# A change to a kernel

A Trainium2 kernel in Tile for eight cores. Each change is traced through the code before it is run; then its result is given, and at the end why.

## The inputs

From the reference program:

~~~python
kernel_name = 'mk_decoder_preln_d1_seqx_r4_25435a'
~~~

The reference program's inputs, by name, type and shape, before any split over the cores:

~~~text
x: bfloat16 [8, 512, 256]
ctx_1024: bfloat16 [8, 64, 256]
L0_attn_Wq: bfloat16 [256, 256]
L0_attn_bq: bfloat16 [256]
L0_attn_Wk: bfloat16 [256, 256]
L0_attn_bk: bfloat16 [256]
L0_attn_Wv: bfloat16 [256, 256]
L0_attn_bv: bfloat16 [256]
L0_attn_Wo: bfloat16 [256, 256]
L0_xattn_ln_gamma: bfloat16 [256]
L0_xattn_ln_beta: bfloat16 [256]
L0_xattn_w_q: bfloat16 [256, 1024]
L0_xattn_w_kv: bfloat16 [256, 2048]
L0_xattn_w_out: bfloat16 [1024, 256]
L0_xattn_b_out: bfloat16 [256]
L0_xattn_gate: bfloat16 [1]
L0_ffn_proj: bfloat16 [256, 16]
L0_ffn_C1: bfloat16 [16, 128]
L0_ffn_Win1: bfloat16 [257, 128]
L0_ffn_Wout1: bfloat16 [1024, 128]
L0_ffn_C2: bfloat16 [16, 128]
L0_ffn_Win2: bfloat16 [1025, 128]
L0_ffn_Wout2: bfloat16 [256, 128]
~~~

## The kernel

This version passes the check below.

~~~python
import numpy as np
import ml_dtypes
import concourse.bass as bass
import concourse.tile as tile
from concourse import mybir
from concourse.kernels.custom_comms.mesh import tile_mesh_allgather_device
BF = mybir.dt.bfloat16
F32 = mybir.dt.float32
AF = mybir.ActivationFunctionType
OP = mybir.AluOpType
AX = mybir.AxisListType
def input_shard_spec():
    b = ("core_a", "core_b", "hbm")
    return {"x": (b, None, None), "ctx_1024": (b, None, None)}
def _consts():
    bf = ml_dtypes.bfloat16
    ident = np.eye(128, dtype=np.float32)
    blk = np.zeros((128, 8, 16), np.float32)
    for hp in range(8):
        blk[:64, hp, 2 * hp] = 1.0
        blk[64:, hp, 2 * hp + 1] = 1.0
    sel = np.zeros((128, 8, 128), np.float32)
    for h in range(16):
        sel[h, h // 2, (h % 2) * 64 : (h % 2) * 64 + 64] = 1.0
    mrow = np.zeros((128, 8), np.float32)
    mrow[127, 0:4] = -4.0e9
    mrow[0, 4:8] = -4.0e9
    cb = np.concatenate([ident, mrow, blk.reshape(128, 128), sel.reshape(128, 1024)], axis=1).astype(bf)
    invk = np.tile(1.0 / np.arange(1, 17, dtype=np.float32), (128, 1))
    kv = np.tile(np.arange(1, 17, dtype=np.float32), (128, 1))
    m32 = np.ones((128, 32), np.float32)
    m32[:, 0] = 0.0
    m32[:, 16] = 0.0
    cf = np.concatenate([invk, kv, m32], axis=1).astype(np.float32)
    return cb, cf
def kernel(tc, ins, outs):
    nc = tc.nc
    V, S, G, T, SP = nc.vector, nc.scalar, nc.gpsimd, nc.tensor, nc.sync
    x_in = ins["x"]
    out = outs[0]
    cb_np, cf_np = _consts()
    cb_d = nc.inline_tensor(cb_np, name="cb_c")
    cf_d = nc.inline_tensor(cf_np, name="cf_c")
    from contextlib import ExitStack
    with ExitStack() as es:
        cp = es.enter_context(tc.tile_pool(name="const", bufs=1))
        wp = es.enter_context(tc.tile_pool(name="work", bufs=2))
        ps = es.enter_context(tc.tile_pool(name="ps", bufs=2, space=bass.MemoryType.PSUM))
        pools = [es.enter_context(tc.tile_pool(name=f"pm{k}", bufs=1, space=bass.MemoryType.PSUM)) for k in range(4)]
        def const(shape, dt, name):
            return cp.tile(shape, dt, name=name)
        def slot():
            return ps.tile([128, 1024], F32, name="slot")
        turn = [0]
        banks = [(1, 2, 3)]
        def misc(shape, dt=F32, k=None):
            if k is None:
                turn[0] += 1
                k = banks[0][turn[0] % len(banks[0])]
            return pools[k].tile(list(shape), dt, name=f"misc{k}")
        x_sb = const([128, 4, 256], BF, "x_sb")
        xv = x_in[0].rearrange("(i p) e -> p i e", p=128)
        cb = const([128, 136 + 128 + 1024], BF, "cb")
        cf = const([128, 64], F32, "cf")
        wqk = const([128, 2, 2, 256], BF, "wqk")
        rows = const([128, 128], BF, "rows")
        rows2 = const([128, 128], BF, "rows2")
        wv = const([128, 2, 256], BF, "wv")
        wo = const([128, 2, 256], BF, "wo")
        bvb = const([128, 256], BF, "bvb")
        ctx = const([64, 256], BF, "ctx")
        wkv = const([128, 2, 2048], BF, "wkv")
        wxq = const([128, 2, 1024], BF, "wxq")
        wxo = const([128, 8, 256], BF, "wxo")
        gb = const([128, 257], BF, "gb")
        proj = const([128, 2, 16], BF, "proj")
        c12 = const([16, 2, 128], BF, "c12")
        win1 = const([128, 2, 128], BF, "win1")
        wout1 = const([128, 8, 128], BF, "wout1")
        win2 = const([128, 8, 128], BF, "win2")
        wout2 = const([128, 2, 128], BF, "wout2")
        wqkT = const([128, 2, 2, 16, 32], BF, "wqkT")
        Vs = const([128, 4, 16, 17], BF, "Vs")
        kvbd = const([128, 2, 8, 128], BF, "kvbd")
        def two(n):
            return ins[n].rearrange("(a p) e -> p a e", p=128)
        V.memset(rows[:], 0.0)
        V.memset(wqkT[:], 0.0)
        V.memset(rows2[:], 0.0)
        V.memset(Vs[:, :, :, 16:17], 1.0)
        qbd = [const([128, 4, 4, 128], BF, f"qbd{k}") for k in range(3)]
        G.memset(qbd[0][:], 0.0)
        rv = rows.rearrange("p (j d) -> p j d", j=4)
        SP.dma_start(out=x_sb[:, 0:2, :], in_=xv[:, 0:2, :])
        S.dma_start(out=cb[:, 0:136], in_=cb_d[:, 0:136])
        SP.dma_start(out=x_sb[:, 2:4, :], in_=xv[:, 2:4, :])
        S.dma_start(out=wqk[:, 1], in_=two("L0_attn_Wk"))
        S.preload_act_table_set("natural_log_exp_and_others")
        SP.dma_start(out=rv[0:4, :, 0:16], in_=ins["L0_attn_bq"].rearrange("(g j d) -> g j d", g=4, j=4))
        SP.dma_start(out=rv[4:8, :, 0:16], in_=ins["L0_attn_bk"].rearrange("(g j d) -> g j d", g=4, j=4))
        SP.dma_start(out=wqk[:, 0], in_=two("L0_attn_Wq"))
        SP.dma_start(out=wv[:], in_=two("L0_attn_Wv"))
        G.dma_start(out=bvb[:], in_=ins["L0_attn_bv"][:].unsqueeze(0).broadcast_to([128, 256]))
        G.dma_start(out=cf[:], in_=cf_d[:, :])
        SP.dma_start(out=wo[:], in_=two("L0_attn_Wo"))
        SP.dma_start(out=ctx[:], in_=ins["ctx_1024"][0])
        SP.dma_start(out=wkv[:], in_=two("L0_xattn_w_kv"))
        SP.dma_start(out=wxq[:], in_=two("L0_xattn_w_q"))
        SP.dma_start(out=wxo[:], in_=two("L0_xattn_w_out"))
        G.memset(qbd[1][:], 0.0)
        G.memset(kvbd[:, 0], 0.0)
        G.memset(kvbd[:, 1], 0.0)
        G.dma_start(out=rows2[0:2, :], in_=ins["L0_xattn_ln_gamma"].rearrange("(a p) -> a p", a=2))
        G.dma_start(out=rows2[2:4, :], in_=ins["L0_xattn_ln_beta"].rearrange("(a p) -> a p", a=2))
        G.dma_start(out=rows2[4:5, :], in_=ins["L0_ffn_Win1"][256:257, :])
        G.dma_start(out=rows2[5:6, :], in_=ins["L0_ffn_Win2"][1024:1025, :])
        G.dma_start(out=gb[:, 0:256], in_=ins["L0_xattn_b_out"][:].unsqueeze(0).broadcast_to([128, 256]))
        G.dma_start(out=gb[:, 256:257], in_=ins["L0_xattn_gate"][:].unsqueeze(0).broadcast_to([128, 1]))
        G.dma_start(out=cb[:, 136:], in_=cb_d[:, 136:])
        G.memset(qbd[2][:], 0.0)
        SP.dma_start(out=proj[:], in_=two("L0_ffn_proj"))
        SP.dma_start(out=c12[:, 0, :], in_=ins["L0_ffn_C1"][:, :])
        SP.dma_start(out=c12[:, 1, :], in_=ins["L0_ffn_C2"][:, :])
        SP.dma_start(out=win1[:], in_=ins["L0_ffn_Win1"][0:256, :].rearrange("(a p) r -> p a r", p=128))
        SP.dma_start(out=wout1[:], in_=two("L0_ffn_Wout1"))
        SP.dma_start(out=win2[:], in_=ins["L0_ffn_Win2"][0:1024, :].rearrange("(a p) r -> p a r", p=128))
        SP.dma_start(out=wout2[:], in_=two("L0_ffn_Wout2"))
        ident = cb[:, 0:128]
        mrow = cb[:, 128:136]
        blk = cb[:, 136:264].rearrange("p (a c) -> p a c", a=8)
        sel = cb[:, 264:].rearrange("p (a c) -> p a c", a=8)
        invk = cf[:, 0:16]
        kvec = cf[:, 16:32]
        m32 = cf[:, 32:64]
        _eps = {}
        def epsc(v):
            if v not in _eps:
                t = const([128, 1], F32, f"eps{len(_eps)}")
                V.memset(t[:], v)
                _eps[v] = t
            return _eps[v][:]
        for v in (1e-5, 1e-10, float(-np.log(2.0))):
            epsc(v)
        def stats(src, n, name, eps, scale=1.0, lnb=0.0):
            st = wp.tile([128, n, 6], F32, name=name + "st")
            mv = wp.tile([128, n, 2], F32, name=name + "mv")
            for i, s in enumerate(src):
                V.bn_stats(st[:, i, :], s)
                V.bn_aggr(mv[:, i, :], st[:, i, :])
            lr = wp.tile([128, n], F32, name=name + "lr")
            r = wp.tile([128, n], F32, name=name + "r")
            S.activation(lr[:], mv[:, :, 1], AF.Ln, bias=epsc(eps), scale=scale)
            S.activation(r[:], lr[:], AF.Exp, scale=-0.5, bias=lnb)
            return mv, r
        xnT = const([128, 2, 512], BF, "xnT")
        cols = const([128, 8], F32, "cols")
        ms = tc.manual_schedule(engines={mybir.EngineType.PE, mybir.EngineType.Activation, mybir.EngineType.DVE})
        ms.__enter__()
        def wTp(w, ec, k):
            p = misc([128, 256], BF, k=k)
            for fc in range(2):
                T.transpose(p[:, fc * 128 : fc * 128 + 128], wqk[:, w, fc, ec * 128 : ec * 128 + 128], ident)
            return p
        def wTc(w, ec, p):
            S.copy(wqkT[:, w, ec, :, 0:16], p.rearrange("p (h d) -> p h d", h=16))
        def xnp(h, mv0, r0):
            p = misc([128, 2, 256], BF, k=2 + h)
            for i in range(2):
                xn = wp.tile([128, 256], BF, name="xn", bufs=4)
                V.tensor_scalar(xn[:], x_sb[:, 2 * h + i, :], mv0[:, i, 0:1], r0[:, i : i + 1], op0=OP.subtract, op1=OP.mult)
                for ec in range(2):
                    T.transpose(p[:, ec, i * 128 : i * 128 + 128], xn[:, ec * 128 : ec * 128 + 128], ident)
            return p
        a0 = stats([x_sb[:, i, :] for i in range(2)], 2, "ln0", 1e-5)
        w0 = wTp(1, 0, 0)
        w1 = wTp(1, 1, 1)
        wTc(1, 0, w0)
        a1 = stats([x_sb[:, 2 + i, :] for i in range(2)], 2, "ln0", 1e-5)
        p0 = xnp(0, *a0)
        p1 = xnp(1, *a1)
        wTc(1, 1, w1)
        V.tensor_copy(xnT[:, :, 0:256], p0[:])
        V.tensor_copy(xnT[:, :, 256:512], p1[:])
        w0 = wTp(0, 0, 0)
        w1 = wTp(0, 1, 1)
        wTc(0, 0, w0)
        wTc(0, 1, w1)
        pr = misc([128, 8], BF, k=2)
        T.transpose(pr[:], rows[0:8, :], ident[0:8, 0:8])
        V.tensor_copy(cols[:], pr[:])
        QT = const([128, 4, 4, 128], BF, "QT")
        KT = const([128, 4, 512], BF, "KT")
        def kproj(g, eng):
            p = misc([128, 512])
            for ec in range(2):
                T.matmul(p[:, 0:512], lhsT=wqkT[:, 1, ec, 4 * g : 4 * g + 4, :].rearrange("p h d -> p (h d)"), rhs=xnT[:, ec, :], start=ec == 0, stop=ec == 1)
            if eng == 0:
                S.activation(KT[:, g, :], p[:, 0:512], AF.Identity, bias=cols[:, 4 + g : 5 + g])
            else:
                V.tensor_scalar(KT[:, g, :], p[:, 0:512], cols[:, 4 + g : 5 + g], None, op0=OP.add)
        def qproj(i):
            p = misc([128, 512])
            for g in range(4):
                for ec in range(2):
                    T.matmul(p[:, g * 128 : g * 128 + 128], lhsT=wqkT[:, 0, ec, 4 * g : 4 * g + 4, :].rearrange("p h d -> p (h d)"), rhs=xnT[:, ec, i * 128 : i * 128 + 128], start=ec == 0, stop=ec == 1)
            if i == 0:
                for j in range(4):
                    V.tensor_scalar(qbd[0][32 * j : 32 * j + 32, 0, j, :], p[32 * j : 32 * j + 32, 0:128], cols[32 * j : 32 * j + 32, 0:1], None, op0=OP.add)
            V.tensor_tensor(QT[:, i], p[:, 0:512].rearrange("p (g q) -> p g q", g=4), cols[:, 0:4].unsqueeze(2).broadcast_to([128, 4, 128]), op=OP.add)
            for ga, gb_ in ((1, 2), (2, 4)) if i == 0 else ((0, 4),):
                for j in range(4):
                    G.tensor_copy(qbd[i % 3][32 * j : 32 * j + 32, ga:gb_, j, :], QT[32 * j : 32 * j + 32, i, ga:gb_, :])
        kproj(0, 0)
        qproj(0)
        ms.__exit__(None, None, None)
        def transp4(src, dst):
            p = misc([128, 2, 256], BF)
            for ec in range(2):
                for fc in range(2):
                    T.transpose(p[:, ec, fc * 128 : fc * 128 + 128], src[:, fc, ec * 128 : ec * 128 + 128], ident)
            V.tensor_copy(dst, p[:])
        wvT = const([128, 2, 256], BF, "wvT")
        def vproj():
            transp4(wv, wvT[:])
            for kt in range(4):
                p = misc([128, 256])
                for ec in range(2):
                    T.matmul(p[:], lhsT=xnT[:, ec, kt * 128 : kt * 128 + 128], rhs=wvT[:, ec, :], start=ec == 0, stop=ec == 1)
                V.tensor_tensor(Vs[:, kt, :, 0:16], p.rearrange("p (h d) -> p h d", h=16), bvb.rearrange("p (h d) -> p h d", h=16), op=OP.add)
        atts = {}
        sa_exp = []
        def sa(i):
            att = wp.tile([128, 256], BF, name="att", bufs=4)
            atts[i] = att
            o = misc([128, 16, 17], k=i)
            pend = []
            def pv(g, Ps):
                for j in range(4):
                    for kt in range(4):
                        T.matmul(o[:, 4 * g + j, :], lhsT=Ps[kt // 2][:, kt % 2, j, :], rhs=Vs[:, kt, 4 * g + j, :], start=kt == 0, stop=kt == 3)
                if g == 3:
                    r = wp.tile([128, 16], F32, name="sar")
                    V.reciprocal(r[:], o[:, :, 16])
                    V.tensor_tensor(
                        att.rearrange("p (j d) -> p j d", j=16),
                        o[:, :, 0:16],
                        r[:].unsqueeze(2).broadcast_to([128, 16, 16]),
                        op=OP.mult,
                    )
            for u in range(8):
                g, kh = u // 2, u % 2
                sl = slot()
                for k2 in range(2):
                    kt = 2 * kh + k2
                    mk = 0 if (i == 0 and kt == 3) else 4 if (i == 3 and kt == 0) else None
                    T.matmul(sl[:, k2 * 512 : k2 * 512 + 512], lhsT=KT[:, g, kt * 128 : kt * 128 + 128], rhs=qbd[i % 3][:, g].rearrange("p j q -> p (j q)"), start=True, stop=mk is None)
                    if mk is not None:
                        q = 0 if mk == 0 else 127
                        T.matmul(sl[:, k2 * 512 : k2 * 512 + 512].rearrange("p (j q) -> p j q", j=4)[:, :, q : q + 1], lhsT=ident, rhs=mrow[:, mk : mk + 4], start=False, stop=True)
                P = wp.tile([128, 2, 4, 128], BF, name="P", bufs=6)
                sa_exp.append(S.activation(P.rearrange("p a b c -> p (a b c)"), sl[:], AF.Exp, scale=0.25))
                if kh == 0 and g > 0:
                    pv(g - 1, pend)
                    pend = []
                pend.append(P)
                yield u
            pv(3, pend)
        woT = const([128, 2, 256], BF, "woT")
        Gm = const([128, 2, 1024], BF, "Gm")
        U = const([128, 8, 256], BF, "U")
        wout1T = const([128, 1024], BF, "wout1T")
        wout2T = const([128, 256], BF, "wout2T")
        bt = const([1, 256], BF, "bt")
        ones1 = const([1, 128], BF, "ones1")
        V.memset(ones1[:], 1.0)
        cols2 = const([128, 6], F32, "cols2")
        def precompute():
            transp4(wo, woT[:])
            ctxT = const([128, 2, 64], BF, "ctxT")
            p = misc([128, 2, 64], BF)
            for ec in range(2):
                T.transpose(p[:, ec, :], ctx[:, ec * 128 : ec * 128 + 128], ident[0:64, 0:64])
            V.tensor_copy(ctxT[:], p[:])
            yield
            for w in range(2):
                p = misc([128, 8, 64])
                for hp in range(8):
                    for ec in range(2):
                        T.matmul(p[:, hp, :], lhsT=wkv[:, ec, w * 1024 + hp * 128 : w * 1024 + hp * 128 + 128], rhs=ctxT[:, ec, :], start=ec == 0, stop=ec == 1)
                for a in range(2):
                    V.tensor_copy(kvbd[64 * a : 64 * a + 64, w, :, 64 * a : 64 * a + 64], p[64 * a : 64 * a + 64])
                yield
            wxqT = const([128, 8, 256], BF, "wxqT")
            for q in range(2):
                p = misc([128, 4, 256], BF)
                for h4 in range(4):
                    for ec in range(2):
                        hp = 4 * q + h4
                        T.transpose(p[:, h4, ec * 128 : ec * 128 + 128], wxq[:, ec, hp * 128 : hp * 128 + 128], ident)
                V.tensor_copy(wxqT[:, 4 * q : 4 * q + 4, :], p[:])
            yield
            for ec in range(2):
                for q in range(2):
                    p = misc([128, 4, 128])
                    for h4 in range(4):
                        hp = 4 * q + h4
                        T.matmul(p[:, h4, :], lhsT=wxqT[:, hp, ec * 128 : ec * 128 + 128], rhs=kvbd[:, 0, hp, :], start=True, stop=True)
                    V.tensor_copy(Gm[:, ec, q * 512 : q * 512 + 512], p.rearrange("p a b -> p (a b)"))
                yield
            e2 = const([128, 1], F32, "e2")
            th = const([128, 1], F32, "th")
            with tc.issue_after(sa_exp[-1].ins):
                S.activation(e2[:], gb[:, 256:257], AF.Exp, scale=2.0)
            V.tensor_scalar(e2[:], e2[:], 1.0, None, op0=OP.add)
            V.reciprocal(e2[:], e2[:])
            V.tensor_scalar(th[:], e2[:], -2.0, 1.0, op0=OP.mult, op1=OP.add)
            G.tensor_scalar(bt[:], gb[0:1, 0:256], th[0:1, :], None, op0=OP.mult)
            for q in range(4):
                p = misc([128, 2, 256])
                for h2 in range(2):
                    T.matmul(p[:, h2, :], lhsT=kvbd[:, 1, 2 * q + h2, :], rhs=wxo[:, 2 * q + h2, :], start=True, stop=True)
                V.tensor_scalar(U[:, 2 * q : 2 * q + 2, :], p[:], th[:], None, op0=OP.mult)
                if q % 2:
                    yield
            pr = misc([128, 6], BF)
            T.transpose(pr[:], rows2[0:6, :], ident[0:6, 0:6])
            V.tensor_copy(cols2[:], pr[:])
            p = misc([128, 8, 128], BF)
            for o8 in range(8):
                T.transpose(p[:, o8, :], wout1[:, o8, :], ident)
            V.tensor_copy(wout1T[:], p.rearrange("p a b -> p (a b)"))
            p = misc([128, 2, 128], BF)
            for o2 in range(2):
                T.transpose(p[:, o2, :], wout2[:, o2, :], ident)
            V.tensor_copy(wout2T[:], p.rearrange("p a b -> p (a b)"))
            yield
        def ln_T(k, src, eps, scale, dst, name, affine, keep=None):
            mv, r = stats([src[:]], 1, name, eps, scale)
            if keep is not None:
                (S.copy if k == 3 else V.tensor_copy)(keep[:], src[:])
            z = wp.tile([128, 256], BF, name=name + "z")
            V.tensor_scalar(z[:], src[:], mv[:, 0, 0:1], r[:, 0:1], op0=OP.subtract, op1=OP.mult)
            p = misc([128, 2, 128], BF, k=k)
            for ec in range(2):
                T.transpose(p[:, ec, :], z[:, ec * 128 : ec * 128 + 128], ident)
            if affine:
                for ec in range(2):
                    V.tensor_scalar(dst[:, ec, :], p[:, ec, :], cols2[:, ec : 1 + ec], cols2[:, 2 + ec : 3 + ec], op0=OP.mult, op1=OP.add)
            else:
                V.tensor_copy(dst[:], p[:])
        last_act = {}
        rT_inst = {}
        res = {}
        def xa(i, att):
            p = misc([128, 2, 128], BF, k=i)
            for fc in range(2):
                T.transpose(p[:, fc, :], att[:, fc * 128 : fc * 128 + 128], ident)
            attT = wp.tile([128, 2, 128], BF, name="attT")
            V.tensor_copy(attT[:], p[:])
            def x1_mm(y, start, stop):
                T.matmul(y[:], lhsT=ident, rhs=x_sb[:, i, :], start=start, stop=False)
                for fc in range(2):
                    T.matmul(y[:], lhsT=attT[:, fc, :], rhs=woT[:, fc, :], start=False, stop=stop and fc == 1)
            x1 = misc([128, 256], k=i)
            x1_mm(x1, True, True)
            x2T = wp.tile([128, 2, 128], BF, name="x2T")
            ln_T(i, x1, 1e-10, 1.0 + 1e-5, x2T, "l1", True)
            px = wp.tile([128, 8, 128], BF, name="px")
            n = 8 if i == 3 else 4
            for h0 in range(0, 8, n):
                s = slot() if i == 3 else misc([128, 512], k=i)
                for h4 in range(n):
                    hp = h0 + h4
                    for ec in range(2):
                        T.matmul(s[:, h4 * 128 : h4 * 128 + 128], lhsT=Gm[:, ec, hp * 128 : hp * 128 + 128], rhs=x2T[:, ec, :], start=ec == 0, stop=ec == 1)
                S.activation(px[:, h0 : h0 + n, :].rearrange("p a b -> p (a b)"), s[:], AF.Exp, scale=0.125)
            den = misc([16, 128], k=i)
            for hp in range(8):
                T.matmul(den[:], lhsT=blk[:, hp, :], rhs=px[:, hp, :], start=hp == 0, stop=hp == 7)
            ld = wp.tile([16, 128], F32, name="ld")
            rT = wp.tile([16, 128], BF, name="rT")
            S.activation(ld[:], den[:], AF.Ln)
            rT_inst[i] = S.activation(rT[:], ld[:], AF.Exp, scale=-1.0)
            if i == 3:
                yield
            pn = wp.tile([128, 8, 128], BF, name="pn")
            for h0 in range(0, 8, n):
                rb = (slot() if i == 3 else misc([128, 512], k=i)).rearrange("p (a b) -> p a b", b=128)
                for h4 in range(n):
                    T.matmul(rb[:, h4, :], lhsT=sel[0:16, h0 + h4, :], rhs=rT[:], start=True, stop=True)
                V.tensor_tensor(pn[:, h0 : h0 + n, :], px[:, h0 : h0 + n, :], rb[:], op=OP.mult)
            x2p = misc([128, 256], k=i)
            x1_mm(x2p, True, False)
            T.matmul(x2p[:], lhsT=ones1[:], rhs=bt[:], start=False, stop=False)
            for hp in range(8):
                T.matmul(x2p[:], lhsT=pn[:, hp, :], rhs=U[:, hp, :], start=False, stop=hp == 7)
            xfT = wp.tile([128, 2, 128], BF, name="xfT", bufs=4)
            x2 = wp.tile([128, 256], F32, name="x2", bufs=4)
            ln_T(i, x2p, 1e-5, 1.0, xfT, "l2", False, x2)
            gt_ = misc([128, 512], k=i)
            lg = gt_[:, 0:16]
            zw = gt_[:, 16:144]
            for ec in range(2):
                T.matmul(lg, lhsT=xfT[:, ec, :], rhs=proj[:, ec, :], start=ec == 0, stop=ec == 1)
            for ec in range(2):
                T.matmul(zw, lhsT=win1[:, ec, :], rhs=xfT[:, ec, :], start=ec == 0, stop=ec == 1)
            st = wp.tile([128, 6], F32, name="gst")
            mv = wp.tile([128, 2], F32, name="gmv")
            V.bn_stats(st[:], lg)
            V.bn_aggr(mv[:], st[:])
            lr = wp.tile([128, 1], F32, name="glr")
            rh = wp.tile([128, 1], F32, name="grh")
            S.activation(lr[:], mv[:, 1:2], AF.Ln, bias=epsc(1e-5))
            S.activation(rh[:], lr[:], AF.Exp, scale=-0.5, bias=epsc(float(-np.log(2.0))))
            so = wp.tile([128, 16], F32, name="so")
            tmp = wp.tile([128, 16], F32, name="gtmp")
            V.max(so[:, 0:8], lg)
            V.match_replace(tmp[:], so[:, 0:8], lg, -3.0e38)
            V.max(so[:, 8:16], tmp[:])
            zws = wp.tile([128, 128], F32, name="zws")
            V.tensor_scalar(zws[:], zw, cols2[:, 4:5], None, op0=OP.add)
            zz = wp.tile([128, 32], F32, name="zz")
            zu = wp.tile([128, 16], F32, name="zu")
            V.tensor_scalar(zz[:, 0:16], so[:], so[:, 0:1], rh[:], op0=OP.subtract, op1=OP.mult)
            V.tensor_scalar(zu[:], lg, so[:, 0:1], rh[:], op0=OP.subtract, op1=OP.mult)
            V.tensor_tensor(zz[:, 16:32], zz[:, 0:16], zz[:, 0:16], op=OP.mult)
            cs = wp.tile([128, 32], F32, name="cs")
            V.tensor_tensor_scan(cs[:], m32, zz[:], 0.0, op0=OP.mult, op1=OP.add)
            mean = wp.tile([128, 16], F32, name="mean")
            V.tensor_tensor(mean[:], cs[:, 0:16], invk, op=OP.mult)
            t = wp.tile([128, 16], F32, name="gt")
            V.tensor_tensor(t[:], cs[:, 0:16], mean[:], op=OP.mult)
            V.scalar_tensor_tensor(t[:], t[:], 1.0, cs[:, 16:32], op0=OP.add, op1=OP.subtract)
            dl = wp.tile([128, 16], F32, name="dl")
            V.scalar_tensor_tensor(dl[:], t[:], 0.0, invk, op0=OP.max, op1=OP.mult)
            dc = wp.tile([128, 16], F32, name="dc")
            V.tensor_scalar(dc[:], dl[:], 1e-18, None, op0=OP.max)
            S.activation(dc[:], dc[:], AF.Ln)
            sq = wp.tile([128, 16], F32, name="sq")
            last_act[i] = S.activation(sq[:], dc[:], AF.Exp, scale=0.5)
            w = wp.tile([128, 16], F32, name="gw")
            V.tensor_tensor(w[:], mean[:], zz[:, 0:16], op=OP.subtract)
            V.tensor_tensor(w[:], w[:], w[:], op=OP.mult)
            cnt = wp.tile([128, 1], F32, name="cnt")
            V.scalar_tensor_tensor(t[:], w[:], 0.0, dl[:], op0=OP.add, op1=OP.is_le, accum_out=cnt[:])
            tau = wp.tile([128, 16], F32, name="tau")
            V.tensor_tensor(tau[:], mean[:], sq[:], op=OP.subtract)
            ts = wp.tile([128, 1], F32, name="ts")
            V.scalar_tensor_tensor(w[:], kvec, cnt[:], tau[:], op0=OP.is_equal, op1=OP.mult, accum_out=ts[:])
            V.tensor_scalar(zu[:], zu[:], ts[:], 0.0, op0=OP.subtract, op1=OP.max)
            ap = wp.tile([128, 16], BF, name="ap")
            V.tensor_tensor(ap[:], zu[:], zu[:], op=OP.mult)
            pt = gt_[:, 400:464].bitcast(BF)[0:16, :]
            T.transpose(pt, ap[:], ident)
            aT = wp.tile([16, 128], BF, name="aT")
            V.tensor_copy(aT[:], pt)
            for k in range(2):
                T.matmul(gt_[:, 144 + 128 * k : 272 + 128 * k], lhsT=c12[:, k, :], rhs=aT[:], start=True, stop=True)
            z1 = wp.tile([128, 128], BF, name="z1", bufs=4)
            V.tensor_tensor(z1[:], gt_[:, 144:272], zws[:], op=OP.mult)
            g2s = wp.tile([128, 128], F32, name="g2s", bufs=4)
            V.tensor_copy(g2s[:], gt_[:, 272:400])
            res[i] = (x2, z1, g2s)
            yield
        gelu_inst = {}
        mine = const([128, 4, 256], BF, "mine")
        def ffn(i, x2, z1, g2s):
            hs = wp.tile([128, 8, 128], BF, name="hs")
            h = slot()
            for oc in range(8):
                T.matmul(h[:, oc * 128 : oc * 128 + 128], lhsT=wout1T[:, oc * 128 : oc * 128 + 128], rhs=z1[:], start=True, stop=True)
            gelu_inst[i] = S.activation(hs.rearrange("p a b -> p (a b)"), h[:], AF.Gelu)
            z2p = misc([128, 128], k=i)
            for oc in range(8):
                T.matmul(z2p[:], lhsT=win2[:, oc, :], rhs=hs[:, oc, :], start=oc == 0, stop=oc == 7)
            z2 = wp.tile([128, 128], BF, name="z2")
            V.scalar_tensor_tensor(z2[:], z2p[:], cols2[:, 5:6], g2s[:], op0=OP.add, op1=OP.mult)
            op = misc([128, 256], k=i)
            T.matmul(op[:], lhsT=z2[:], rhs=wout2T[:], start=True, stop=True)
            V.tensor_tensor(mine[:, i, :], op[:], x2[:], op=OP.add)
        pre = precompute()
        for u in sa(0):
            if u == 0:
                banks[0] = (1, 2, 3)
                kproj(1, 0)
                vproj()
            if u in (1, 3):
                kproj(2 + u // 2, 1)
            if u == 3:
                banks[0] = (2, 3)
            if u == 2:
                qproj(1)
            if u == 7:
                qproj(2)
            if u >= 2:
                next(pre, None)
        for _ in pre:
            pass
        def run(g):
            for _ in g:
                pass
        run(xa(0, atts[0]))
        for i in range(1, 4):
            for u in sa(i):
                if u == 0 and i == 1:
                    qproj(3)
            if i < 3:
                run(xa(i, atts[i]))
        every = const([128, 4, 8, 256], BF, "every")
        run(xa(3, atts[3]))
        with tc.issue_after(last_act[3].ins):
            for i in range(4):
                ffn(i, *res[i])
        with tc.collective(replica_groups=[list(range(8))], shared_outs=[every[:, i] for i in range(4)], sems=4) as cc:
            for i in range(4):
                cc.remote_dma_broadcast_einops(every[:, i], mine[:, i], remote_sem=cc.sems[i], repeat="R p f -> S p R f")
            for i in range(4):
                cc.wait_inc(cc.sems[i], 16, acquire=[every[:, i]])
        for i in range(4):
            ov = out[:, i * 128 : i * 128 + 128, :].rearrange("r p e -> p r e")
            SP.dma_start(out=ov[:, 0:4], in_=every[:, i, 0:4])
            SP.dma_start(out=ov[:, 4:8], in_=every[:, i, 4:8])
~~~

## The check

Each version is built for the chip and then run in the instruction-level simulator with its race detector on. The run must end, and the outputs must be finite and agree with the reference within bounds. A version can fail by a data race, a semaphore race, a deadlock, NaN or inf, wrong values, a read of memory that it has not written, or a refusal by the build. The simulator fills memory that was never written with NaN and refuses most reads of bytes that still belong to an earlier tile. Tile gives a tile its slot at its first write; tiles of one tag take their slots in the order in which the code first writes them, while other ready work may be reordered; a deadlock over slots is found when the kernel is built. The race detector takes semaphore waits and drains, with what follows from them, as order. Queue order serves between TensorE's matmuls and transposes, except in the row-tile case below; on another engine it does not order a compute instruction's write after an earlier compute instruction's read, whatever the distance. It also counts as data races, when nothing orders them, two engines on one PSUM bank and 32-partition quadrant, reads included; two matmuls from different row tiles of one tiling mode into one bank and quadrant; and two Pool instructions in which different Q7 cores both read or both write the same 16 partitions, the cores being counted from each operand's start partition. A wait on an engine's compute instruction covers its earlier compute instructions. Most reads of SBUF or PSUM bytes last written under another tensor's name are refused, padding included.

## Change 1, to the kernel above

~~~diff
--- before.py
+++ after.py
@@ -44,7 +44,7 @@
     from contextlib import ExitStack
     with ExitStack() as es:
         cp = es.enter_context(tc.tile_pool(name="const", bufs=1))
-        wp = es.enter_context(tc.tile_pool(name="work", bufs=2))
+        wp = es.enter_context(tc.tile_pool(name="work", bufs=4))
         ps = es.enter_context(tc.tile_pool(name="ps", bufs=2, space=bass.MemoryType.PSUM))
         pools = [es.enter_context(tc.tile_pool(name=f"pm{k}", bufs=1, space=bass.MemoryType.PSUM)) for k in range(4)]
         def const(shape, dt, name):
@@ -198,21 +198,28 @@
                 S.activation(KT[:, g, :], p[:, 0:512], AF.Identity, bias=cols[:, 4 + g : 5 + g])
             else:
                 V.tensor_scalar(KT[:, g, :], p[:, 0:512], cols[:, 4 + g : 5 + g], None, op0=OP.add)
-        def qproj(i):
-            p = misc([128, 512])
+        def qproj(i, defer=False, k=None):
+            p = misc([128, 512], k=k)
             for g in range(4):
                 for ec in range(2):
                     T.matmul(p[:, g * 128 : g * 128 + 128], lhsT=wqkT[:, 0, ec, 4 * g : 4 * g + 4, :].rearrange("p h d -> p (h d)"), rhs=xnT[:, ec, i * 128 : i * 128 + 128], start=ec == 0, stop=ec == 1)
+            def rest():
+                V.tensor_tensor(QT[:, i], p[:, 0:512].rearrange("p (g q) -> p g q", g=4), cols[:, 0:4].unsqueeze(2).broadcast_to([128, 4, 128]), op=OP.add)
+                for ga, gb_ in ((1, 2), (2, 4)) if i == 0 else ((0, 4),):
+                    for j in range(4):
+                        G.tensor_copy(qbd[i % 3][32 * j : 32 * j + 32, ga:gb_, j, :], QT[32 * j : 32 * j + 32, i, ga:gb_, :])
             if i == 0:
                 for j in range(4):
                     V.tensor_scalar(qbd[0][32 * j : 32 * j + 32, 0, j, :], p[32 * j : 32 * j + 32, 0:128], cols[32 * j : 32 * j + 32, 0:1], None, op0=OP.add)
-            V.tensor_tensor(QT[:, i], p[:, 0:512].rearrange("p (g q) -> p g q", g=4), cols[:, 0:4].unsqueeze(2).broadcast_to([128, 4, 128]), op=OP.add)
-            for ga, gb_ in ((1, 2), (2, 4)) if i == 0 else ((0, 4),):
-                for j in range(4):
-                    G.tensor_copy(qbd[i % 3][32 * j : 32 * j + 32, ga:gb_, j, :], QT[32 * j : 32 * j + 32, i, ga:gb_, :])
+            if defer:
+                return rest
+            rest()
+        def qproj_at(i):
+            qproj(i, k=3)
         kproj(0, 0)
-        qproj(0)
-        ms.__exit__(None, None, None)
+        qproj_mm = qproj(0, defer=True)
+        kproj(1, 1)
+        qproj_mm()
         def transp4(src, dst):
             p = misc([128, 2, 256], BF)
             for ec in range(2):
@@ -220,33 +227,21 @@
                     T.transpose(p[:, ec, fc * 128 : fc * 128 + 128], src[:, fc, ec * 128 : ec * 128 + 128], ident)
             V.tensor_copy(dst, p[:])
         wvT = const([128, 2, 256], BF, "wvT")
-        def vproj():
-            transp4(wv, wvT[:])
-            for kt in range(4):
-                p = misc([128, 256])
-                for ec in range(2):
-                    T.matmul(p[:], lhsT=xnT[:, ec, kt * 128 : kt * 128 + 128], rhs=wvT[:, ec, :], start=ec == 0, stop=ec == 1)
-                V.tensor_tensor(Vs[:, kt, :, 0:16], p.rearrange("p (h d) -> p h d", h=16), bvb.rearrange("p (h d) -> p h d", h=16), op=OP.add)
+        def vproj(kt):
+            p = misc([128, 256])
+            for ec in range(2):
+                T.matmul(p[:], lhsT=xnT[:, ec, kt * 128 : kt * 128 + 128], rhs=wvT[:, ec, :], start=ec == 0, stop=ec == 1)
+            V.tensor_tensor(Vs[:, kt, :, 0:16], p.rearrange("p (h d) -> p h d", h=16), bvb.rearrange("p (h d) -> p h d", h=16), op=OP.add)
         atts = {}
-        sa_exp = []
         def sa(i):
             att = wp.tile([128, 256], BF, name="att", bufs=4)
             atts[i] = att
             o = misc([128, 16, 17], k=i)
-            pend = []
-            def pv(g, Ps):
-                for j in range(4):
+            def pv(g, Ps, hs_):
+                for j in hs_:
                     for kt in range(4):
                         T.matmul(o[:, 4 * g + j, :], lhsT=Ps[kt // 2][:, kt % 2, j, :], rhs=Vs[:, kt, 4 * g + j, :], start=kt == 0, stop=kt == 3)
-                if g == 3:
-                    r = wp.tile([128, 16], F32, name="sar")
-                    V.reciprocal(r[:], o[:, :, 16])
-                    V.tensor_tensor(
-                        att.rearrange("p (j d) -> p j d", j=16),
-                        o[:, :, 0:16],
-                        r[:].unsqueeze(2).broadcast_to([128, 16, 16]),
-                        op=OP.mult,
-                    )
+            Ps = {}
             for u in range(8):
                 g, kh = u // 2, u % 2
                 sl = slot()
@@ -258,13 +253,23 @@
                         q = 0 if mk == 0 else 127
                         T.matmul(sl[:, k2 * 512 : k2 * 512 + 512].rearrange("p (j q) -> p j q", j=4)[:, :, q : q + 1], lhsT=ident, rhs=mrow[:, mk : mk + 4], start=False, stop=True)
                 P = wp.tile([128, 2, 4, 128], BF, name="P", bufs=6)
-                sa_exp.append(S.activation(P.rearrange("p a b c -> p (a b c)"), sl[:], AF.Exp, scale=0.25))
-                if kh == 0 and g > 0:
-                    pv(g - 1, pend)
-                    pend = []
-                pend.append(P)
+                S.activation(P.rearrange("p a b c -> p (a b c)"), sl[:], AF.Exp, scale=0.25)
+                Ps.setdefault(g, []).append(P)
+                if g > 0:
+                    pv(g - 1, Ps[g - 1], (0, 1) if kh == 0 else (2, 3))
                 yield u
-            pv(3, pend)
+            def finish():
+                pv(3, Ps[3], range(4))
+                r = wp.tile([128, 16], F32, name="sar")
+                V.reciprocal(r[:], o[:, :, 16])
+                V.tensor_tensor(
+                    att.rearrange("p (j d) -> p j d", j=16),
+                    o[:, :, 0:16],
+                    r[:].unsqueeze(2).broadcast_to([128, 16, 16]),
+                    op=OP.mult,
+                )
+            sa_fin[i] = finish
+        sa_fin = {}
         woT = const([128, 2, 256], BF, "woT")
         Gm = const([128, 2, 1024], BF, "Gm")
         U = const([128, 8, 256], BF, "U")
@@ -275,7 +280,6 @@
         V.memset(ones1[:], 1.0)
         cols2 = const([128, 6], F32, "cols2")
         def precompute():
-            transp4(wo, woT[:])
             ctxT = const([128, 2, 64], BF, "ctxT")
             p = misc([128, 2, 64], BF)
             for ec in range(2):
@@ -298,6 +302,11 @@
                         hp = 4 * q + h4
                         T.transpose(p[:, h4, ec * 128 : ec * 128 + 128], wxq[:, ec, hp * 128 : hp * 128 + 128], ident)
                 V.tensor_copy(wxqT[:, 4 * q : 4 * q + 4, :], p[:])
+                yield
+            transp4(wo, woT[:])
+            pr = misc([128, 6], BF)
+            T.transpose(pr[:], rows2[0:6, :], ident[0:6, 0:6])
+            V.tensor_copy(cols2[:], pr[:])
             yield
             for ec in range(2):
                 for q in range(2):
@@ -306,12 +315,11 @@
                         hp = 4 * q + h4
                         T.matmul(p[:, h4, :], lhsT=wxqT[:, hp, ec * 128 : ec * 128 + 128], rhs=kvbd[:, 0, hp, :], start=True, stop=True)
                     V.tensor_copy(Gm[:, ec, q * 512 : q * 512 + 512], p.rearrange("p a b -> p (a b)"))
-                yield
+                    yield
             e2 = const([128, 1], F32, "e2")
             th = const([128, 1], F32, "th")
-            with tc.issue_after(sa_exp[-1].ins):
-                S.activation(e2[:], gb[:, 256:257], AF.Exp, scale=2.0)
-            V.tensor_scalar(e2[:], e2[:], 1.0, None, op0=OP.add)
+            S.activation(e2[:], gb[:, 256:257], AF.Exp, scale=2.0)
+            G.tensor_scalar(e2[:], e2[:], 1.0, None, op0=OP.add)
             V.reciprocal(e2[:], e2[:])
             V.tensor_scalar(th[:], e2[:], -2.0, 1.0, op0=OP.mult, op1=OP.add)
             G.tensor_scalar(bt[:], gb[0:1, 0:256], th[0:1, :], None, op0=OP.mult)
@@ -320,51 +328,73 @@
                 for h2 in range(2):
                     T.matmul(p[:, h2, :], lhsT=kvbd[:, 1, 2 * q + h2, :], rhs=wxo[:, 2 * q + h2, :], start=True, stop=True)
                 V.tensor_scalar(U[:, 2 * q : 2 * q + 2, :], p[:], th[:], None, op0=OP.mult)
-                if q % 2:
-                    yield
-            pr = misc([128, 6], BF)
-            T.transpose(pr[:], rows2[0:6, :], ident[0:6, 0:6])
-            V.tensor_copy(cols2[:], pr[:])
+                yield
             p = misc([128, 8, 128], BF)
             for o8 in range(8):
                 T.transpose(p[:, o8, :], wout1[:, o8, :], ident)
             V.tensor_copy(wout1T[:], p.rearrange("p a b -> p (a b)"))
+            yield
             p = misc([128, 2, 128], BF)
             for o2 in range(2):
                 T.transpose(p[:, o2, :], wout2[:, o2, :], ident)
             V.tensor_copy(wout2T[:], p.rearrange("p a b -> p (a b)"))
             yield
-        def ln_T(k, src, eps, scale, dst, name, affine, keep=None):
-            mv, r = stats([src[:]], 1, name, eps, scale)
-            if keep is not None:
-                (S.copy if k == 3 else V.tensor_copy)(keep[:], src[:])
+        def bn(src, name):
+            st = wp.tile([128, 6], F32, name=name + "st")
+            mv = wp.tile([128, 2], F32, name=name + "mv")
+            V.bn_stats(st[:], src)
+            V.bn_aggr(mv[:], st[:])
+            return mv
+        def rstd(mv, name, eps, scale=1.0, bias=0.0):
+            lr = wp.tile([128, 1], F32, name=name + "lr")
+            r = wp.tile([128, 1], F32, name=name + "r")
+            S.activation(lr[:], mv[:, 1:2], AF.Ln, bias=epsc(eps), scale=scale)
+            S.activation(r[:], lr[:], AF.Exp, scale=-0.5, bias=bias)
+            return r
+        def ln_apply(act, src, mv, r, name):
             z = wp.tile([128, 256], BF, name=name + "z")
-            V.tensor_scalar(z[:], src[:], mv[:, 0, 0:1], r[:, 0:1], op0=OP.subtract, op1=OP.mult)
-            p = misc([128, 2, 128], BF, k=k)
-            for ec in range(2):
-                T.transpose(p[:, ec, :], z[:, ec * 128 : ec * 128 + 128], ident)
-            if affine:
-                for ec in range(2):
-                    V.tensor_scalar(dst[:, ec, :], p[:, ec, :], cols2[:, ec : 1 + ec], cols2[:, 2 + ec : 3 + ec], op0=OP.mult, op1=OP.add)
+            if act:
+                nmr = wp.tile([128, 1], F32, name=name + "nmr")
+                V.tensor_scalar(nmr[:], mv[:, 0:1], r[:], -1.0, op0=OP.mult, op1=OP.mult)
+                S.activation(z[:], src, AF.Identity, bias=nmr[:], scale=r[:])
             else:
-                V.tensor_copy(dst[:], p[:])
-        last_act = {}
-        rT_inst = {}
+                V.tensor_scalar(z[:], src, mv[:, 0:1], r[:], op0=OP.subtract, op1=OP.mult)
+            return z
+        def evac(act, dst, src):
+            (S.copy if act else V.tensor_copy)(dst, src)
         res = {}
-        def xa(i, att):
+        mine = const([128, 4, 256], BF, "mine")
+        def xa(i):
+            att = atts[i]
+            act1 = i == 3
+            act2 = i >= 2
             p = misc([128, 2, 128], BF, k=i)
             for fc in range(2):
                 T.transpose(p[:, fc, :], att[:, fc * 128 : fc * 128 + 128], ident)
             attT = wp.tile([128, 2, 128], BF, name="attT")
-            V.tensor_copy(attT[:], p[:])
+            evac(act1, attT[:], p[:])
+            yield
             def x1_mm(y, start, stop):
                 T.matmul(y[:], lhsT=ident, rhs=x_sb[:, i, :], start=start, stop=False)
                 for fc in range(2):
                     T.matmul(y[:], lhsT=attT[:, fc, :], rhs=woT[:, fc, :], start=False, stop=stop and fc == 1)
             x1 = misc([128, 256], k=i)
             x1_mm(x1, True, True)
+            mv = bn(x1[:], "l1")
+            yield
+            r = rstd(mv, "l1", 1e-10, 1.0 + 1e-5)
+            z = ln_apply(act1, x1[:], mv, r, "l1")
+            yield
+            p = misc([128, 2, 128], BF, k=i)
+            for ec in range(2):
+                T.transpose(p[:, ec, :], z[:, ec * 128 : ec * 128 + 128], ident)
             x2T = wp.tile([128, 2, 128], BF, name="x2T")
-            ln_T(i, x1, 1e-10, 1.0 + 1e-5, x2T, "l1", True)
+            for ec in range(2):
+                if act1:
+                    S.activation(x2T[:, ec, :], p[:, ec, :], AF.Identity, bias=cols2[:, 2 + ec : 3 + ec], scale=cols2[:, ec : 1 + ec])
+                else:
+                    V.tensor_scalar(x2T[:, ec, :], p[:, ec, :], cols2[:, ec : 1 + ec], cols2[:, 2 + ec : 3 + ec], op0=OP.mult, op1=OP.add)
+            yield
             px = wp.tile([128, 8, 128], BF, name="px")
             n = 8 if i == 3 else 4
             for h0 in range(0, 8, n):
@@ -374,51 +404,60 @@
                     for ec in range(2):
                         T.matmul(s[:, h4 * 128 : h4 * 128 + 128], lhsT=Gm[:, ec, hp * 128 : hp * 128 + 128], rhs=x2T[:, ec, :], start=ec == 0, stop=ec == 1)
                 S.activation(px[:, h0 : h0 + n, :].rearrange("p a b -> p (a b)"), s[:], AF.Exp, scale=0.125)
+                yield
             den = misc([16, 128], k=i)
             for hp in range(8):
                 T.matmul(den[:], lhsT=blk[:, hp, :], rhs=px[:, hp, :], start=hp == 0, stop=hp == 7)
             ld = wp.tile([16, 128], F32, name="ld")
             rT = wp.tile([16, 128], BF, name="rT")
             S.activation(ld[:], den[:], AF.Ln)
-            rT_inst[i] = S.activation(rT[:], ld[:], AF.Exp, scale=-1.0)
-            if i == 3:
-                yield
+            S.activation(rT[:], ld[:], AF.Exp, scale=-1.0)
+            yield
             pn = wp.tile([128, 8, 128], BF, name="pn")
             for h0 in range(0, 8, n):
                 rb = (slot() if i == 3 else misc([128, 512], k=i)).rearrange("p (a b) -> p a b", b=128)
                 for h4 in range(n):
                     T.matmul(rb[:, h4, :], lhsT=sel[0:16, h0 + h4, :], rhs=rT[:], start=True, stop=True)
                 V.tensor_tensor(pn[:, h0 : h0 + n, :], px[:, h0 : h0 + n, :], rb[:], op=OP.mult)
+                yield
             x2p = misc([128, 256], k=i)
             x1_mm(x2p, True, False)
             T.matmul(x2p[:], lhsT=ones1[:], rhs=bt[:], start=False, stop=False)
             for hp in range(8):
                 T.matmul(x2p[:], lhsT=pn[:, hp, :], rhs=U[:, hp, :], start=False, stop=hp == 7)
+            mv = bn(x2p[:], "l2")
+            yield
+            r = rstd(mv, "l2", 1e-5)
+            x2 = wp.tile([128, 256], F32, name="x2", bufs=4)
+            z = ln_apply(act2, x2p[:], mv, r, "l2")
+            evac(act2, x2[:], x2p[:])
+            yield
+            p = misc([128, 2, 128], BF, k=i)
+            for ec in range(2):
+                T.transpose(p[:, ec, :], z[:, ec * 128 : ec * 128 + 128], ident)
             xfT = wp.tile([128, 2, 128], BF, name="xfT", bufs=4)
-            x2 = wp.tile([128, 256], F32, name="x2", bufs=4)
-            ln_T(i, x2p, 1e-5, 1.0, xfT, "l2", False, x2)
-            gt_ = misc([128, 512], k=i)
-            lg = gt_[:, 0:16]
-            zw = gt_[:, 16:144]
+            evac(act2, xfT[:], p[:])
+            yield
+            gp = misc([128, 512], k=i)
+            lg = gp[:, 0:16]
+            zw = gp[:, 16:144]
             for ec in range(2):
                 T.matmul(lg, lhsT=xfT[:, ec, :], rhs=proj[:, ec, :], start=ec == 0, stop=ec == 1)
             for ec in range(2):
                 T.matmul(zw, lhsT=win1[:, ec, :], rhs=xfT[:, ec, :], start=ec == 0, stop=ec == 1)
-            st = wp.tile([128, 6], F32, name="gst")
-            mv = wp.tile([128, 2], F32, name="gmv")
-            V.bn_stats(st[:], lg)
-            V.bn_aggr(mv[:], st[:])
-            lr = wp.tile([128, 1], F32, name="glr")
-            rh = wp.tile([128, 1], F32, name="grh")
-            S.activation(lr[:], mv[:, 1:2], AF.Ln, bias=epsc(1e-5))
-            S.activation(rh[:], lr[:], AF.Exp, scale=-0.5, bias=epsc(float(-np.log(2.0))))
+            mv = bn(lg, "g")
             so = wp.tile([128, 16], F32, name="so")
             tmp = wp.tile([128, 16], F32, name="gtmp")
             V.max(so[:, 0:8], lg)
             V.match_replace(tmp[:], so[:, 0:8], lg, -3.0e38)
             V.max(so[:, 8:16], tmp[:])
+            rh = rstd(mv, "g", 1e-5, 1.0, epsc(float(-np.log(2.0))))
             zws = wp.tile([128, 128], F32, name="zws")
-            V.tensor_scalar(zws[:], zw, cols2[:, 4:5], None, op0=OP.add)
+            if act2:
+                S.activation(zws[:], zw, AF.Identity, bias=cols2[:, 4:5])
+            else:
+                V.tensor_scalar(zws[:], zw, cols2[:, 4:5], None, op0=OP.add)
+            yield
             zz = wp.tile([128, 32], F32, name="zz")
             zu = wp.tile([128, 16], F32, name="zu")
             V.tensor_scalar(zz[:, 0:16], so[:], so[:, 0:1], rh[:], op0=OP.subtract, op1=OP.mult)
@@ -429,20 +468,23 @@
             mean = wp.tile([128, 16], F32, name="mean")
             V.tensor_tensor(mean[:], cs[:, 0:16], invk, op=OP.mult)
             t = wp.tile([128, 16], F32, name="gt")
+            w = wp.tile([128, 16], F32, name="gw")
+            E = V if i == 3 else G
             V.tensor_tensor(t[:], cs[:, 0:16], mean[:], op=OP.mult)
+            E.tensor_tensor(w[:], mean[:], zz[:, 0:16], op=OP.subtract)
             V.scalar_tensor_tensor(t[:], t[:], 1.0, cs[:, 16:32], op0=OP.add, op1=OP.subtract)
+            E.tensor_tensor(w[:], w[:], w[:], op=OP.mult)
             dl = wp.tile([128, 16], F32, name="dl")
             V.scalar_tensor_tensor(dl[:], t[:], 0.0, invk, op0=OP.max, op1=OP.mult)
             dc = wp.tile([128, 16], F32, name="dc")
             V.tensor_scalar(dc[:], dl[:], 1e-18, None, op0=OP.max)
+            cnt = wp.tile([128, 1], F32, name="cnt")
+            V.scalar_tensor_tensor(t[:], w[:], 0.0, dl[:], op0=OP.add, op1=OP.is_le, accum_out=cnt[:])
+            yield
             S.activation(dc[:], dc[:], AF.Ln)
             sq = wp.tile([128, 16], F32, name="sq")
-            last_act[i] = S.activation(sq[:], dc[:], AF.Exp, scale=0.5)
-            w = wp.tile([128, 16], F32, name="gw")
-            V.tensor_tensor(w[:], mean[:], zz[:, 0:16], op=OP.subtract)
-            V.tensor_tensor(w[:], w[:], w[:], op=OP.mult)
-            cnt = wp.tile([128, 1], F32, name="cnt")
-            V.scalar_tensor_tensor(t[:], w[:], 0.0, dl[:], op0=OP.add, op1=OP.is_le, accum_out=cnt[:])
+            S.activation(sq[:], dc[:], AF.Exp, scale=0.5)
+            yield
             tau = wp.tile([128, 16], F32, name="tau")
             V.tensor_tensor(tau[:], mean[:], sq[:], op=OP.subtract)
             ts = wp.tile([128, 1], F32, name="ts")
@@ -450,67 +492,98 @@
             V.tensor_scalar(zu[:], zu[:], ts[:], 0.0, op0=OP.subtract, op1=OP.max)
             ap = wp.tile([128, 16], BF, name="ap")
             V.tensor_tensor(ap[:], zu[:], zu[:], op=OP.mult)
-            pt = gt_[:, 400:464].bitcast(BF)[0:16, :]
+            yield
+            pt = gp[:, 400:464].bitcast(BF)[0:16, :]
             T.transpose(pt, ap[:], ident)
             aT = wp.tile([16, 128], BF, name="aT")
-            V.tensor_copy(aT[:], pt)
+            evac(act2, aT[:], pt)
+            yield
             for k in range(2):
-                T.matmul(gt_[:, 144 + 128 * k : 272 + 128 * k], lhsT=c12[:, k, :], rhs=aT[:], start=True, stop=True)
+                T.matmul(gp[:, 144 + 128 * k : 272 + 128 * k], lhsT=c12[:, k, :], rhs=aT[:], start=True, stop=True)
             z1 = wp.tile([128, 128], BF, name="z1", bufs=4)
-            V.tensor_tensor(z1[:], gt_[:, 144:272], zws[:], op=OP.mult)
+            V.tensor_tensor(z1[:], gp[:, 144:272], zws[:], op=OP.mult)
             g2s = wp.tile([128, 128], F32, name="g2s", bufs=4)
-            V.tensor_copy(g2s[:], gt_[:, 272:400])
+            evac(act2, g2s[:], gp[:, 272:400])
             res[i] = (x2, z1, g2s)
             yield
-        gelu_inst = {}
-        mine = const([128, 4, 256], BF, "mine")
-        def ffn(i, x2, z1, g2s):
+        def ffn(i):
+            x2, z1, g2s = res[i]
             hs = wp.tile([128, 8, 128], BF, name="hs")
-            h = slot()
-            for oc in range(8):
-                T.matmul(h[:, oc * 128 : oc * 128 + 128], lhsT=wout1T[:, oc * 128 : oc * 128 + 128], rhs=z1[:], start=True, stop=True)
-            gelu_inst[i] = S.activation(hs.rearrange("p a b -> p (a b)"), h[:], AF.Gelu)
+            if i == 2:
+                hh = [misc([128, 512], k=q) for q in range(2)]
+                hh = [(0, 4, hh[0][:]), (4, 8, hh[1][:])]
+            else:
+                hh = [(0, 8, slot()[:])]
+            for a, b, h in hh:
+                for oc in range(a, b):
+                    T.matmul(h[:, (oc - a) * 128 : (oc - a) * 128 + 128], lhsT=wout1T[:, oc * 128 : oc * 128 + 128], rhs=z1[:], start=True, stop=True)
+            yield
+            for a, b, h in hh:
+                S.activation(hs[:, a:b, :].rearrange("p a b -> p (a b)"), h, AF.Gelu)
+            yield
             z2p = misc([128, 128], k=i)
             for oc in range(8):
                 T.matmul(z2p[:], lhsT=win2[:, oc, :], rhs=hs[:, oc, :], start=oc == 0, stop=oc == 7)
             z2 = wp.tile([128, 128], BF, name="z2")
             V.scalar_tensor_tensor(z2[:], z2p[:], cols2[:, 5:6], g2s[:], op0=OP.add, op1=OP.mult)
+            yield
             op = misc([128, 256], k=i)
             T.matmul(op[:], lhsT=z2[:], rhs=wout2T[:], start=True, stop=True)
             V.tensor_tensor(mine[:, i, :], op[:], x2[:], op=OP.add)
-        pre = precompute()
-        for u in sa(0):
-            if u == 0:
-                banks[0] = (1, 2, 3)
-                kproj(1, 0)
-                vproj()
-            if u in (1, 3):
-                kproj(2 + u // 2, 1)
-            if u == 3:
-                banks[0] = (2, 3)
-            if u == 2:
-                qproj(1)
-            if u == 7:
-                qproj(2)
-            if u >= 2:
-                next(pre, None)
-        for _ in pre:
-            pass
-        def run(g):
-            for _ in g:
-                pass
-        run(xa(0, atts[0]))
-        for i in range(1, 4):
+            yield
+        bg = []
+        def advance(n=1):
+            for g in list(bg):
+                for _ in range(n):
+                    if next(g, "end") == "end":
+                        bg.remove(g)
+                        break
+        def startup():
+            banks[0] = (1, 2, 3)
+            transp4(wv, wvT[:])
+            yield
+            vproj(0)
+            vproj(1)
+            yield
+            kproj(2, 1)
+            vproj(2)
+            vproj(3)
+            yield
+            kproj(3, 1)
+            yield
+            qproj(1)
+            yield
+            banks[0] = (2, 3)
+            yield from precompute()
+        bg.append(startup())
+        for i in range(4):
             for u in sa(i):
-                if u == 0 and i == 1:
-                    qproj(3)
-            if i < 3:
-                run(xa(i, atts[i]))
+                if u == 0 and i > 0:
+                    sa_fin[i - 1]()
+                    bg.append(xa(i - 1))
+                if u == 4 and i in (1, 2):
+                    qproj_at(i + 1)
+                advance(1)
+                if i == 0 and u >= 4:
+                    advance(1)
+        sa_fin[3]()
+        bg.append(xa(3))
+        while bg:
+            advance()
+        fs = [ffn(i) for i in range(4)]
+        for f in fs[:3]:
+            next(f)
+        for f in fs[:3]:
+            next(f)
+        next(fs[3])
+        next(fs[0])
+        next(fs[3])
+        next(fs[0])
+        for f in fs[1:]:
+            next(f)
+            next(f)
+        ms.__exit__(None, None, None)
         every = const([128, 4, 8, 256], BF, "every")
-        run(xa(3, atts[3]))
-        with tc.issue_after(last_act[3].ins):
-            for i in range(4):
-                ffn(i, *res[i])
         with tc.collective(replica_groups=[list(range(8))], shared_outs=[every[:, i] for i in range(4)], sems=4) as cc:
             for i in range(4):
                 cc.remote_dma_broadcast_einops(every[:, i], mine[:, i], remote_sem=cc.sems[i], repeat="R p f -> S p R f")
~~~

### Trace

1. The hunks in order.
 - `work` pool `bufs` goes from 2 to 4, for tags without their own count.
 - `qproj` gains `defer` and `k`. The QT add and the Pool copies move into `rest()`, and `qproj_at` uses bank pool 3.
 - `kproj(1, 1)` now comes before the loop. `ms.__exit__` moves to after the ffn stages, so PE, Activation and DVE keep code order throughout.
 - `vproj` handles one `kt` per call, and `transp4(wv, ...)` moves to `startup`.
 - `sa` splits `pv` by heads, (0, 1) and then (2, 3). The tail becomes `sa_fin[i]`.
 - `precompute` is reordered with more yields, and one e2 op moves to Pool.
 - `xa` becomes a finely yielding generator with some work moved to ScalarE and Pool.
 - `ffn` becomes a generator. For i == 2 it uses pools 0 and 1 instead of `slot()`.
 - The driver is now `bg`, `advance`, `startup` and a final hand-ordered ffn sequence.

2. Space. The work tags at the new count are mainly `px`, `pn` and `hs` (2048 bytes each) and `attT`, `x2T`, `l1z`, `l2z` and `zws` (512 each), plus about thirty small ones. Two extra buffers of each come to roughly 20 to 25 KiB per partition. The largest constants are `every` (16 KiB), three `qbd` (12 KiB) and `wkv` (8 KiB), for about 100 KiB in all. Trainium2 has about 208 KiB usable per partition, so the total is far from the limit.

3. PSUM banks. `slot` is 4096 bytes, two banks, times two: four banks. `pm0` to `pm3` take one each, eight in all, as before.

4. Start of the schedule. `kproj(0, 0)` takes turn 1 (k=2), `qproj(0)` turn 2 (k=3) and `kproj(1, 1)` turn 3 (k=1). Does the deferred `rest()` read a replaced tile? Bank 3 gets no new tile before `qproj_mm()`, so it does not.

5. KT against the scores of `sa(0)`. Trips u=0,1 use g=0 and u=2,3 use g=1, both written before the loop. u=4 needs `KT[:, 2]`, from `startup` step 3, run after u=2. u=6 needs `KT[:, 3]`, from step 4, run after u=3. Both come in time.

6. Vs against `pv` of `sa(0)`, by hand. The generator body runs up to `yield u`, and only then does the driver call `advance(1)`.
 - u=0: scores and exp; g is 0, so there is no `pv`. The advance runs `startup` to its first yield: `transp4(wv, wvT[:])`.
 - u=1: scores and exp. The advance runs `vproj(0)` and `vproj(1)`, writing `Vs[:, 0, :, 0:16]` and `Vs[:, 1, :, 0:16]`.
 - u=2: g=1, kh=0. Before the yield, `pv(g - 1, Ps[g - 1], (0, 1) if kh == 0 else (2, 3))` runs as `pv(0, Ps[0], (0, 1))`. Its inner loop is `for kt in range(4)` with `rhs=Vs[:, kt, 4 * g + j, :]`, so it reads `Vs[:, 2, 0, :]`, `Vs[:, 3, 0, :]` and the same for head 1.
 - Only after that does the advance of u=2 run `kproj(2, 1)`, `vproj(2)` and `vproj(3)`.

7. Does anything write those bytes earlier? The only other write to `Vs` is `V.memset(Vs[:, :, :, 16:17], 1.0)`, which covers column 16 alone. Columns 0 to 15 of kt=2 and 3 have no writer before the u=2 matmuls in code order. Tile takes dependencies from the order of the trace, so it records `vproj(2)` as a write after those reads and cannot turn it into a producer. The manual schedule also keeps PE in code order, and `vproj(2)`'s matmuls come later on PE. In the replaced driver, all of `vproj()` ran at u == 0, ahead of the first `pv`.

8. The consequence. `Vs` is a constant tile with its own slot, so the bytes are unwritten and hold NaN in the simulator. The `o` sums of heads 0 and 1 of tile 0 take them through kt=2 and kt=3. No choice of schedule avoids it.

9. Could a slot deadlock at build come first? `startup` has five steps, then `precompute` 16 yields: ctxT, w twice, wxqT twice, woT and cols2, four Gm, four U, wout1T, wout2T. `sa(0)` advances 4 + 8 = 12 steps and `sa(1)` 8 more. Steps 21 and 22 (the end) fall at u=0 and u=1 of `sa(2)`. From u=2, `o` of `sa(2)` holds bank 2, by which time `startup` has ended. In `sa(1)`, `o` holds bank 1 while `precompute` uses banks 2 and 3. No cycle appears.

10. The other interleavings. `xa(0)` needs `woT` and `cols2` (step 11, by the end of `sa(0)`), Gm (step 15, at u=2 of `sa(1)`, against px at u=4) and U (step 19, in `sa(1)`, against x2p in `sa(2)`). All come first. `qproj_at` uses bank 3 at u=4 of `sa(1)` and `sa(2)`, before `o` of `sa(3)` claims it. `qproj(3)` rewrites `qbd[0]` after `sa(0)` has ended.

11. The `P` tag has six buffers, and at most about four are live at a time, including across `sa_fin`. In the ffn tail, `ffn(3)` takes a slot only after the gelu of `ffn(0)`, and `ffn(0)`'s `z2p` takes bank 0 after the gelu of `ffn(2)` has read it. These hold.

12. Operand legality. The Pool ops on `e2` and `w` touch only SBUF, as they must, since Pool cannot reach PSUM. The ScalarE ops read PSUM and write SBUF, which is legal.

13. Weighing. One fault stands, and it is certain on every schedule: the first `pv` of `sa(0)` reads `Vs` for kt=2 and 3 before `vproj(2)` and `vproj(3)` have written it. The build should succeed, and the run should then stop on a read of never-written SBUF. The same fault could instead be reported as NaN in the `o` sums.

Verdict before the run: it reads memory that it has not written, or goes out of bounds (chance of passing: 3 in 100).

### Result

The version read memory that it had not written, or went out of bounds.

~~~text
concourse.bass_interp.WorkerFailure: Worker process crashed during simulation: 1 (exit code 1), 2 (exit code 1), 3 (exit code 1), 4 (exit code 1), 5 (exit code 1), 6 (exit code 1), 7 (exit code 1), 8 (exit code 1)
Worker 1 raised RuntimeError: Attempt to read data for sbuf tensor Vs_136 (id: 27) accessed memory that's partially uninitialized
(The other workers' errors are in this exception's `raised`, and on stderr.)
~~~

## Trying a fix

Steps 6 to 8 found it: `Vs_136` (id 27), which worker 1 reports partially uninitialized, is the `Vs` that `pv(0, ...)` reads at u=2 of `sa(0)`. The split `startup` set it off. `vproj(2)` and `vproj(3)` must run in the advance of u=1, while `kproj(2, 1)` may stay.

~~~diff
--- before.py
+++ after.py
@@ -545,8 +545,8 @@
             vproj(0)
             vproj(1)
-            yield
-            kproj(2, 1)
             vproj(2)
             vproj(3)
+            yield
+            kproj(2, 1)
             yield
             kproj(3, 1)
~~~

All four `vproj` calls now precede the first `pv`, and `KT[:, 2]` is still written after u=2 for its use at u=4. The number of yields is unchanged, so the later deadlines hold, and no space is added. The `misc` tiles still rotate over banks 1 to 3. What remains is a second fault in the long manual schedule or in the new Pool and ScalarE work, which the early stop could have hidden. Chance of passing: 88 in 100.

The patched version passed the check.

The run confirms that the refused read is gone and that nothing behind it fails the check; the patched version was not run on a chip. The patch cures the order and writes no wait by hand: with the writes traced first, Tile makes `pv` wait for them. It gives up part of the spreading: all four `vproj` calls now run in one advance, that of u=1. The "must run in the advance of u=1" above is too narrow: the advance of u=0, after `transp4(wv, wvT[:])`, would also precede `pv`.

## Why change 1 failed

The deciding rule comes from the code and the message: a traced read that precedes its writer makes the writer a later write, and no wait can supply the data. Before the change the whole `vproj()` ran at u == 0, ahead of every `pv`. A chip would be harmed: the Trainium skill states that matmuls run in program order, so `pv` would multiply leftover SBUF bytes into heads 0 and 1 of tile 0 (not run).

The trace in hindsight. The forecast before the first run was right. Step 6 decided it by running the trips by hand, and step 7 closed the search for another writer of columns 0 to 15. The counts recompute: 5 yields in `startup` plus 16 in `precompute`, 12 advances in `sa(0)` and 8 in `sa(1)`, so steps 21 and 22 fall at u=0 and u=1 of `sa(2)`. The space total in step 2 is an estimate far from the limit. The result settles the doubt left in step 13: the read itself was refused, rather than NaN being reported. The patched version keeps the bank, `P` and ffn orders of steps 9 to 11, since `startup` still has five yields, and its run showed no second fault.

To carry over. When producer code is split into a generator that a consumer loop advances after each trip, tabulate by trip which step has run before the consumer's first read. Check every index that read covers, here all four `kt`, not only those already produced.
